# A change to a kernel

A Trainium2 kernel in Tile for eight cores. Each change is traced through the code before it is run; then its result is given, and at the end why.

## The inputs

From the reference program:

~~~python
kernel_name = 'mk_prb_d1_jaxref_r8_3ebd5c'
~~~

The reference program's inputs, by name, type and shape, before any split over the cores:

~~~text
L0_attn_hidden_states: bfloat16 [16, 512, 128]
L0_attn_Wq: bfloat16 [128, 128]
L0_attn_bq: bfloat16 [128]
L0_attn_Wk: bfloat16 [128, 128]
L0_attn_bk: bfloat16 [128]
L0_attn_Wv: bfloat16 [128, 128]
L0_attn_bv: bfloat16 [128]
L0_attn_Wo: bfloat16 [128, 128]
L0_attn_bo: bfloat16 [128]
L0_attn_rel_k: bfloat16 [41, 8]
L0_attn_rel_v: bfloat16 [41, 8]
L0_ffn_g1: bfloat16 [128]
L0_ffn_g2: bfloat16 [128]
L0_ffn_Wq: bfloat16 [128, 128]
L0_ffn_Wkc: bfloat16 [32, 128]
L0_ffn_Wvc: bfloat16 [32, 128]
L0_ffn_Wo: bfloat16 [128, 128]
L0_ffn_Wr: bfloat16 [8, 128]
L0_ffn_expert_bias: bfloat16 [8]
L0_ffn_sW1: bfloat16 [128, 128]
L0_ffn_sW2: bfloat16 [128, 128]
L0_ffn_sW3: bfloat16 [128, 128]
L0_ffn_eW1: bfloat16 [8, 128, 128]
L0_ffn_eW2: bfloat16 [8, 128, 128]
L0_ffn_eW3: bfloat16 [8, 128, 128]
~~~

## The kernel

This version passes the check below. Parts that the changes do not touch are left out, as marked.

~~~python
import numpy as np
import ml_dtypes
import concourse.tile as tile
import concourse.bass as bass
from concourse import mybir
F32 = mybir.dt.float32
F32R = mybir.dt.float32r
BF = mybir.dt.bfloat16
AF = mybir.ActivationFunctionType
OP = mybir.AluOpType
AX = mybir.AxisListType
BIG = 1e30
def input_shard_spec():
    return {"L0_attn_hidden_states": (("core_a", "core_b", "hbm"), None, None)}
def _consts():
    c = {}
    c["ident"] = np.eye(128)
    sel = np.zeros((128, 16, 32)); mr0 = np.zeros((128, 16, 32))
    for o in range(128):
        sel[o, o // 8, o % 8] = 1
        mr0[o, o // 8, 8:24] = 1
    c["sel"] = sel.reshape(128, 512); c["mr0"] = mr0.reshape(128, 512)
# ... lines 23 to 49 left out
    c["mbd"] = mbd.reshape(128, 32); c["seli"] = seli.reshape(128, 128)
    return c
def kernel(tc, ins, outs):
    nc = tc.nc
    V, A, G, T = nc.vector, nc.scalar, nc.gpsimd, nc.tensor
    def full(t):
        return t[tuple(slice(None) for _ in t.shape)]
    A_ = lambda n: full(ins["L0_attn_" + n])
    F_ = lambda n: full(ins["L0_ffn_" + n])
# ... lines 59 to 67 left out
    from contextlib import ExitStack
    RT32 = float(np.sqrt(32.0))
    with ExitStack() as es:
        P1 = es.enter_context(tc.sbuf_pool(name="p1", bufs=1))
        PA = es.enter_context(tc.sbuf_pool(name="pa", bufs=2))
        DP = es.enter_context(tc.tile_pool(name="dp", bufs=1, space=bass.MemoryType.DRAM))
        cur, kept = {}, {}
        def once(pool, shape, dt, name, **k):
            if name not in kept:
                kept[name] = pool.tile(shape, dt, name=name, **k)
            return kept[name]
        def ring(shape, dt=F32, name="S"):
            return cur["ps"].tile(shape, dt, name=name, tag="S", bufs=cur["nS"])
        def misc(shape, dt=F32, name="M"):
            return cur["ps"].tile(shape, dt, name=name, tag="M", bufs=cur["nM"])
        def avb(shape, name):
            return cur["ps"].tile(shape, F32, name=name, tag="AV", bufs=1)
        def mm(out, lhsT, rhs, start, stop=True, **k):
            T.matmul(out, lhsT=lhsT, rhs=rhs, start=start, stop=stop, skip_group_check=True, **k)
        cur.update(ps=es.enter_context(tc.psum_pool(name="ps", bufs=1)), nS=2, nM=3)
        def natural(t, b):
            return t[:, 512 * b:512 * b + 512].rearrange("d (p t) -> d t p", t=4)
        X = P1.tile([128, 8, 128], BF, name="X")
        for b in range(2):
            (nc.scalar if b else nc.sync).dma_start(out=X[:, 4 * b:4 * b + 4, :], in_=x[b].rearrange("(p q) e -> p q e", q=4))
        CF = P1.tile([128, 640], F32, name="CF")
        CB = P1.tile([128, w], BF, name="CB")
        C = {n: CB[:, offs[n][0]:offs[n][0] + offs[n][1]] for n in names}
        ID, IDF, MQ = C["ident"], CF[:, 0:128], CF[:, 128:640]
        def load(ap, shape, name, eng=nc.sync):
            t = P1.tile(shape, BF, name=name)
            eng.dma_start(out=t[:], in_=ap)
            return t
        nc.scalar.dma_start(out=CF[:], in_=cf_d[:, :])
        nc.scalar.dma_start(out=CB[:], in_=cb_d[:, :])
        fWq = load(F_("Wq"), [128, 128], "fWq")
        fWkc = load(F_("Wkc"), [32, 128], "fWkc")
        g12 = P1.tile([128, 2], BF, name="g12")
# ... lines 106 to 111 left out
        cols = P1.tile([128, 4], BF, name="cols")
# ... lines 113 to 120 left out
        bvb = P1.tile([128, 128], BF, name="bvb")
        nc.sync.dma_start(out=bvb[:], in_=A_("bv").partition_broadcast(128))
        rvb = P1.tile([128, 2, 8], BF, name="rvb")
        nc.sync.dma_start(out=rvb[:], in_=bass.AP(rvt, 0, [[0, 128], [320, 2], [1, 8]]))
        aWo = load(A_("Wo"), [128, 128], "aWo")
        bob = P1.tile([128, 128], BF, name="bob")
# ... lines 127 to 129 left out
        ebb = P1.tile([128, 8], BF, name="ebb")
        nc.sync.dma_start(out=ebb[:], in_=F_("expert_bias").partition_broadcast(128))
        Wn = {}
        for n in ("1", "3", "2"):
            t = P1.tile([128, 9, 128], BF, name="Wn" + n)
# ... lines 135 to 137 left out
        Qs = P1.tile([97, 4, 1024], BF, name="Qs", tag="u2")
        Ks = P1.tile([97, 1024], BF, name="Ks")
        wsrc = P1.tile([128, 512], BF, name="wsrc")
        V.memset(wsrc[:], 0.0)
        nc.gpsimd.dma_start(out=Ks[96:97, :], in_=rows_d[:, 0:1024])
        nc.gpsimd.dma_start(out=Qs[96:97, :, :].rearrange("p a b -> p (a b)"), in_=rows_d[:, 1024:5120])
        def warm(n, rhs):
            pj = ring([128, 512])
            for _ in range(n):
                mm(pj[:], wsrc[:, 0:128], rhs, True)
        warm(28, wsrc[:])
        neg = P1.tile([128, 16], F32, name="neg")
        G.memset(neg[:], -0.5)
        wup = P1.tile([128, 1], F32, name="wup")
        A.activation(out=wup[:], in_=neg[:, 0:1], func=AF.Exp)
        zf = P1.tile([128, 128], F32, name="zf")
        G.memset(zf[:], 0.0)
        G.memset(zf[:, 64:96], 1.0)
        VF = P1.tile([128, 2, 8, 128], F32R, name="VF", tag="u1")
        V.tensor_copy(out=VF[:, 0], in_=zf[:].unsqueeze(1).to_broadcast([128, 8, 128]))
        for s in range(4):
            V.tensor_copy(out=VF[:, 1, :, 32 * s:32 * s + 32],
                          in_=(zf[:, 64:96] if s == 3 else zf[:, 0:32]).unsqueeze(1).to_broadcast([128, 8, 32]))
        rkrep = P1.tile([41, 4, 32], BF, name="rkrep")
        TB = P1.tile([128, 4, 70], BF, name="TB")
        rwt = [P1.tile([128, 4, 4, 101], BF, name=f"rw{i}") for i in range(2)]
        NRS = 3
        rst = [P1.tile([128, 16 * 288 + 96], BF, name=f"rs{i}") for i in range(NRS)]
        st = P1.tile([128, 8, 6], F32, name="st")
        mv = P1.tile([128, 8, 2], F32, name="mv")
        vv = P1.tile([128, 2, 2, 4], F32, name="vv")
        nmr = P1.tile([128, 8], F32, name="nmr")
        xnb = P1.tile([128, 8, 128], BF, name="xnb", tag="xnb")
        nx = P1.tile([128, 8, 128], F32, name="nx")
        g12f = P1.tile([128, 2], F32, name="g12f")
        V.tensor_copy(out=g12f[:, 0:1], in_=g12[:, 0:1])
        nh = P1.tile([128, 1024], BF, name="nh")
        nl = P1.tile([128, 1024], BF, name="nl")
        xnT = P1.tile([128, 1024], BF, name="xnT")
        for b in range(2):
# ... lines 178 to 188 left out
            for t in range(4):
                V.tensor_scalar(out=nx[:, 4 * b + t, :], in0=X[:, 4 * b + t, :], scalar1=mv[:, 4 * b + t, 0:1],
                                scalar2=vv[:, b, 1, t:t + 1], op0=OP.subtract, op1=OP.mult)
                T.transpose(ptr[:, t, :], nx[:, 4 * b + t, :], IDF)
            A.activation(out=natural(nh, b), in_=ptr[:], func=AF.Identity, scale=g12f[:, 0:1])
            V.scalar_tensor_tensor(out=natural(nl, b), in0=ptr[:], scalar=g12f[:, 0:1], in1=natural(nh, b), op0=OP.mult, op1=OP.subtract)
        ptw = misc([128, 8, 128], BF)
        T.transpose(ptw[:, 0, :], fWq[:], ID)
        T.transpose(ptw[:, 1, 0:32], fWkc[:], ID[0:32, 0:32])
        T.transpose(ptw[:, 2, 0:32], fWvc[:], ID[0:32, 0:32])
        WqTr = P1.tile([128, 4, 3, 32], BF, name="WqTr")
        WkTr = P1.tile([128, 3, 32], BF, name="WkTr")
        WvfT = P1.tile([128, 32], BF, name="WvfT")
# ... lines 202 to 204 left out
        def fproj(b, h):
            cl = slice(512 * b, 512 * b + 512)
            wt = WkTr[:] if h < 0 else WqTr[:, h]
            dst = Ks[:, cl] if h < 0 else Qs[:, h, cl]
            lo = 32 if h < 0 else 64
            pq = misc([96, 512])
            mm(pq[:], wt.rearrange("p a b -> p (a b)"), nh[:, cl], True, False)
            mm(pq[:], wt.rearrange("p a b -> p (a b)"), nl[:, cl], False)
            A.copy(out=dst[0:96], in_=pq[:])
            V.tensor_tensor(out=dst[lo:lo + 32], in0=pq[lo:lo + 32], in1=dst[lo:lo + 32], op=OP.subtract)
        def fvals(b):
            pv = misc([128, 4, 32])
            for t in range(4):
                cl = slice(512 * b + t * 128, 512 * b + t * 128 + 128)
                mm(pv[:, t, :], nh[:, cl], WvfT[:], t == 0, False)
                mm(pv[:, t, :], nl[:, cl], WvfT[:], False)
            V.tensor_copy(out=VF[:, 0, 4 * b:4 * b + 4, 0:32], in_=pv[:])
            V.tensor_copy(out=VF[:, 1, 4 * b:4 * b + 4, 32:64], in_=pv[:])
# ... lines 223 to 225 left out
        WT = {n: P1.tile([128, 9, 128], BF, name="WT" + n) for n in ("1", "3", "2")}
        WofT = P1.tile([128, 128], F32, name="WofT")
        WrT = P1.tile([128, 8], BF, name="WrT")
        WvT = P1.tile([128, 128], BF, name="WvT")
        WoT = P1.tile([128, 128], BF, name="WoT")
        SELQ = P1.tile([128, 512], BF, name="SELQ")
        D = P1.tile([128, 1], F32, name="D")
        bqk = P1.tile([128, 8], F32, name="bqk")
        WqTx = P1.tile([128, 512], BF, name="WqTx")
        WkTx = P1.tile([128, 512], BF, name="WkTx")
        Qn = P1.tile([128, 2, 4, 512], BF, name="Qn")
        Kn = P1.tile([128, 2, 4, 512], BF, name="Kn")
        MT = P1.tile([128, 128 * 8], BF, name="MT")
        MR = P1.tile([128, 160], BF, name="MR")
        ML = P1.tile([128, 160], BF, name="ML")
        Va = P1.tile([128, 16, 17, 16], BF, name="Va")
        BV = P1.tile([128, 2, 16, 8], F32, name="BV")
        xn = nx
        RS = {}
        def late_memsets():
            with tc.issue_after(pw0.ins):
                late_memsets_()
# ... lines 248 to 262 left out
        def xnt(b):
            ptb = misc([128, 4, 128], BF)
            for t in range(4 * b, 4 * b + 4):
                A.activation(out=xnb[:, t, :], in_=X[:, t, :], func=AF.Identity, scale=vv[:, b, 0, t % 4:t % 4 + 1], bias=nmr[:, t:t + 1])
                T.transpose(ptb[:, t % 4, :], xnb[:, t, :], ID)
            A.copy(out=natural(xnT, b), in_=ptb[:])
        def selw():
            cf = P1.tile([128, 2], F32, name="cf_")
            V.tensor_copy(out=cf[:], in_=cols[:, 2:4])
            V.tensor_tensor(out=D[:], in0=cf[:, 0:1], in1=cf[:, 1:2], op=OP.subtract)
            V.scalar_tensor_tensor(out=SELQ[:], in0=C["mr0"], scalar=D[:], in1=C["sel"], op0=OP.mult, op1=OP.add)
            pwk = misc([128, 512])
            mm(pwk[:], aWk[:], C["sel"], True)
            A.copy(out=WkTx[:], in_=pwk[:])
            pwq = misc([128, 512])
            mm(pwq[:], aWq[:], SELQ[:], True)
            A.copy(out=WqTx[:], in_=pwq[:])
        def selb():
            pb = misc([128, 16])
            for hg in range(4):
                mm(pb[:, hg:hg + 1], SELQ[:, hg * 128:hg * 128 + 128], cols[:, 0:1], hg == 0)
            for hg in range(4):
                mm(pb[:, 4 + hg:5 + hg], C["sel"][:, hg * 128:hg * 128 + 128], cols[:, 1:2], False, False)
                mm(pb[:, 4 + hg:5 + hg], C["sel"][:, hg * 128:hg * 128 + 128], cols[:, 3:4], False)
            V.tensor_copy(out=bqk[:], in_=pb[:, 0:8])
        def qk(b, hg, k):
            pq = misc([128, 512])
            mm(pq[:], (WkTx if k else WqTx)[:, hg * 128:hg * 128 + 128], xnT[:, b * 512:b * 512 + 512], True)
            if k:
                V.scalar_tensor_tensor(out=Kn[:, b, hg, :], in0=pq[:], scalar=bqk[:, 4 + hg:5 + hg], in1=C["ind"], op0=OP.add, op1=OP.add)
            else:
                V.scalar_tensor_tensor(out=Qn[:, b, hg, :], in0=pq[:], scalar=bqk[:, hg:hg + 1], in1=MQ, op0=OP.add, op1=OP.mult)
        def reltabs():
            V.tensor_copy(out=rkrep[:, :, 0:8], in_=rk41[:].unsqueeze(1).to_broadcast([41, 4, 8]))
            pt_ = misc([128, 70])
            mm(pt_[:], rkrep[:].rearrange("p a b -> p (a b)"), C["ohk"][0:41, :], True)
            for g in range(4):
                V.tensor_copy(out=TB[32 * g:32 * g + 32, g, :], in_=pt_[32 * g:32 * g + 32, :])
# ... lines 301 to 303 left out
            ft = P1.tile([128, 4, 8], BF, name="ft")
            V.tensor_copy(out=ft[:], in_=pf_[:])
            fd = DP.tile([512, 8], BF, name="fd")
# ... lines 307 to 311 left out
        def wts1():
            p_ = misc([128, 4, 128], BF)
            T.transpose(p_[:, 0, :], aWv[:], ID)
            T.transpose(p_[:, 1, :], fWo[:], ID)
            T.transpose(p_[:, 2, :], aWo[:], ID)
            T.transpose(p_[:, 3, 0:8], fWr[:], ID[0:8, 0:8])
            V.tensor_copy(out=WvT[:], in_=p_[:, 0, :])
            V.tensor_copy(out=WofT[:], in_=p_[:, 1, :])
# ... lines 320 to 324 left out
        def vals(b):
            pvv = misc([128, 4, 128])
            for t in range(4):
                mm(pvv[:, t, :], xnT[:, (4 * b + t) * 128:(4 * b + t) * 128 + 128], WvT[:], t == 0)
            for v in range(2):
                V.tensor_tensor(out=Va[:, 8 * b + v:8 * b + 8:2, 0:16, 0:8], in0=pvv[:].rearrange("p t (h d) -> p t h d", d=8),
                                in1=BV[:, v].unsqueeze(1).to_broadcast([128, 4, 16, 8]), op=OP.add)
        def near(b, hg, qt):
            u = 4 * b + hg
            rw = rwt[u % 2]
            pr_ = misc([128, 280])
            mm(pr_[:], Qn[:, b, hg, qt * 128:qt * 128 + 128], TB[:].rearrange("p a b -> p (a b)"), True)
            (A.copy if u < 2 else V.tensor_copy)(out=rw[:, qt, :, 0:70], in_=pr_[:].rearrange("p (a b) -> p a b", a=4))
            if qt == 3:
                rd = once(DP, [128, 1616], BF, f"rd{u}")
                nc.sync.dma_start(out=rd[:], in_=rw[:].rearrange("p a b c -> p (a b c)"))
                rs = RS[u] = rst[u % NRS]
                rsv = rs[:, 0:16 * 288].rearrange("p (a c) -> p a c", c=288)
                for i in range(4):
                    src = bass.AP(rd[:].tensor, 32 * i * 1616 + 31, [[1615, 32], [101, 16], [1, 70]])
                    nc.sync.dma_start(out=rsv[32 * i:32 * i + 32, :, 96 + 32 * i + 13:96 + 32 * i + 83], in_=src)
        def moew(n, lo, hi):
            pa = misc([128, 8, 128], BF)
            for e in range(lo, hi):
                T.transpose(pa[:, e - lo, :], Wn[n][:, e, :], ID)
            A.copy(out=WT[n][:, lo:hi, :], in_=pa[:, 0:hi - lo, :])
        from functools import partial as F
        qcs, cms = {}, {}
        cpad = [P1.tile([128, 4, 4, 32], BF, name=f"cpad{i}") for i in range(2)]
        subs = {}
        def sub_a(u, g):
            b, hg = u // 4, u % 4
            if g == 0:
                cms[u] = PA.tile([128, 4, 4], F32, name="cm")
            s = subs[u, g] = misc([128, 4, 96])
            for qt in range(4):
                q0 = qt * 128
                lo = min(max(q0 - 32, 0), 320)
                mm(s[:, qt, :], Qn[32 * g:32 * g + 32, b, hg, q0:q0 + 128], Kn[32 * g:32 * g + 32, b, hg, lo:lo + 192:2], qt == 0, False)
        def sub_b(u, g):
            rs, s = RS[u], subs[u, g]
            for qt in range(4):
                q0 = qt * 128
                lo = min(max(q0 - 32, 0), 320)
                k0, k1 = max(q0 - 32, 0), min(q0 + 160, 512)
                base = (qt * 4 + g) * 288 + 96 + k0 - q0 + 32
                mm(s[:, qt, (k0 - lo) // 2:(k1 - lo) // 2], ID, rs[:, base:base + k1 - k0:2], False)
            V.tensor_reduce(out=cms[u][:, :, g], in_=s[:], axis=AX.X, op=OP.max)
        def set_c(u, off):
            b, hg = u // 4, u % 4
            cp = cpad[u % 2]
            V.tensor_scalar(out=cp[:, :, :, 24], in0=cms[u][:], scalar1=-1.0, scalar2=-off, op0=OP.mult, op1=OP.add)
            pc_ = misc([128, 4, 128])
            for qt in range(4):
                mm(pc_[:, qt, :], cp[:, qt].rearrange("p a b -> p (a b)"), ID, qt == 0)
            qc = qcs[u] = PA.tile([128, 512], BF, name="qc")
            V.tensor_tensor(out=qc[:], in0=pc_[:].rearrange("p a b -> p (a b)"), in1=Qn[:, b, hg, :], op=OP.add)
        pre = [F(fproj, 0, 2), F(fproj, 0, 3), F(xnt, 0), selw, selb, F(qk, 0, 0, 0), late_memsets, reltabs]
        pre += [F(near, 0, 0, qt) for qt in range(4)] + [F(fproj, 1, h) for h in (-1, 0, 1)] + [F(fvals, 1)] + [F(fproj, 1, h) for h in (2, 3)]
        pre += [F(qk, 0, 0, 1), F(qk, 0, 1, 0)] + [F(near, 0, 1, qt) for qt in range(4)] + [F(qk, 0, 1, 1), wts1, F(vals, 0)]
        pre += [F(f, 0, g) for g in range(4) for f in (sub_a, sub_b)] + [F(set_c, 0, 60.0), F(qk, 0, 2, 0), F(qk, 0, 2, 1)]
        class Filler:
            def __init__(self, items, slots):
                self.items, self.n, self.k, self.done = items, slots, 0, 0
            def __call__(self):
                self.k += 1
                upto = min(len(self.items), -(-len(self.items) * self.k // (self.n - 2)))
                while self.done < upto:
                    self.items[self.done]()
                    self.done += 1
        OA = P1.tile([128, 8, 4, 32], F32, name="OA")
        RR = P1.tile([128, 160], F32, name="RR")
        def ffn_out(b, pr, po):
            pe_ = PA.tile([128, 512], F32, name="pe_")
            V.tensor_copy(out=pe_[:], in_=po[:])
            pt3 = misc([128, 4, 128])
            for t in range(4):
                T.transpose(pt3[:, t, :], pe_[:, t:512:4], IDF)
            rl = RR[:, 128 + 16 * b + 8 * pr:136 + 16 * b + 8 * pr].rearrange("p (t h) -> p t h", t=4)
            V.reciprocal(out=rl, in_=pt3[:, :, 64:128:32])
            V.tensor_tensor(out=OA[:, 4 * b:4 * b + 4, 2 * pr:2 * pr + 2, :],
                            in0=pt3[:, :, 0:64].rearrange("p t (h d) -> p t h d", h=2),
                            in1=rl.unsqueeze(3).to_broadcast([128, 4, 2, 32]), op=OP.mult)
        fill = Filler(pre, 16)
        for b in range(2):
            for pr in range(2):
                po = avb([128, 512], "po")
                for kt in range(4):
                    s = ring([128, 2, 512])
                    for j in range(2):
                        h = 2 * pr + j
                        mm(s[:, j, :], Ks[:, b * 512 + kt * 128:b * 512 + kt * 128 + 128], Qs[:, h, b * 512:b * 512 + 512], True)
                    p = PA.tile([128, 2, 512], F32R, name="pfx", tag="pt", bufs=6)
                    A.activation(out=p[:], in_=s[:], func=AF.Exp, scale=1.0 / RT32)
                    for j in range(2):
                        mm(po[:], VF[:, j, b * 4 + kt, :], p[:, j, :], kt == 0 and j == 0, kt == 3 and j == 1)
                    fill()
                ffn_out(b, pr, po)
        X2 = OA[:].rearrange("p t h d -> p t (h d)")
        ss = P1.tile([128, 2, 8], F32, name="ss")
        junk = P1.tile([128, 128], F32, name="junk")
        lg = P1.tile([128, 8, 8], F32, name="lg")
        tk = P1.tile([128, 8, 8], F32, name="tk")
        CBR = {}
        OTs = {}
        def res_a(b):
            po2 = misc([128, 4, 128])
            for t in range(4):
                T.transpose(po2[:, t, :], OA[:, 4 * b + t].rearrange("p h d -> p (h d)"), IDF)
            OT = PA.tile([128, 4, 128], F32, name="OT", tag="pe_")
            A.copy(out=OT[:], in_=po2[:])
            OTs[b] = OT
        def res_b(b):
            OT = OTs[b]
# ... lines 439 to 452 left out
        def res2_a(b):
            cl = slice(512 * b, 512 * b + 512)
            pt2 = misc([128, 4, 128])
            for t in range(4):
                T.transpose(pt2[:, t, :], nx[:, 4 * b + t, :], IDF)
            p2 = pt2[:].rearrange("p a b -> p (a b)")
            A.activation(out=nh[:, cl], in_=p2, func=AF.Identity, scale=g12f[:, 1:2])
            V.scalar_tensor_tensor(out=nl[:, cl], in0=p2, scalar=g12f[:, 1:2], in1=nh[:, cl], op0=OP.mult, op1=OP.subtract)
        def res2_b(b):
            pl = misc([128, 4, 8])
            for t in range(4):
                tok = slice(512 * b + 128 * t, 512 * b + 128 * t + 128)
                mm(pl[:, t, :], nh[:, tok], WrT[:], t == 0, False)
                mm(pl[:, t, :], nl[:, tok], WrT[:], False)
            V.tensor_tensor(out=lg[:, 4 * b:4 * b + 4, :], in0=pl[:], in1=ebb[:].unsqueeze(1).to_broadcast([128, 4, 8]), op=OP.add)
            for t in range(4 * b, 4 * b + 4):
                V.max(out=tk[:, t, :], in_=lg[:, t, :])
        rts = {}
        def route_a():
# ... lines 472 to 474 left out
            V.tensor_tensor(out=rt[:, 0], in0=lg[:], in1=t1b, op=OP.subtract)
            A.activation(out=rt[:, 1], in_=rt[:, 0], func=AF.Exp)
            rz = once(P1, [128, 6, 8], F32, "rz")
            V.tensor_tensor(out=rz[:, 1, :].unsqueeze(2), in0=tk[:, :, 1:2], in1=tk[:, :, 0:1], op=OP.subtract)
            A.activation(out=rz[:, 1, :], in_=rz[:, 1, :], func=AF.Exp)
            V.tensor_reduce(out=rz[:, 0, :], in_=rt[:, 1], axis=AX.X, op=OP.add)
            V.reciprocal(out=rz[:, 0, :], in_=rz[:, 0, :])
            V.scalar_tensor_tensor(out=rz[:, 1, :], in0=rz[:, 1, :], scalar=-1.0, in1=rz[:, 0, :], op0=OP.add, op1=OP.mult)
            A.activation(out=rz[:, 1, :], in_=rz[:, 1, :], func=AF.Exp)
            V.tensor_scalar(out=rz[:, 2, :], in0=rz[:, 1, :], scalar1=1.0, scalar2=None, op0=OP.add)
            V.reciprocal(out=rz[:, 2, :], in_=rz[:, 2, :])
# ... lines 486 to 494 left out
        def route_b():
            cmb = rts["cmb"]
            pc = misc([64, 128], BF)
            T.transpose(pc[:], cmb[:], ID)
            cmT = once(P1, [64, 128], BF, "cmT")
            V.tensor_copy(out=cmT[:], in_=pc[:])
            cd = once(DP, [64, 128], BF, "cd")
            nc.sync.dma_start(out=cd[:], in_=cmT[:])
            for b in range(2):
                cbr = once(P1, [128, 8, 512], BF, f"CBR{b}", tag=f"u{b + 1}")
                nc.sync.dma_start(out=cbr[:], in_=cd[:].rearrange("(e t) q -> e (t q)", e=8)[:, b * 512:b * 512 + 512].partition_broadcast(128))
                CBR[b] = cbr
        def xbias():
            G.tensor_tensor(out=X2[:], in0=X2[:], in1=X[:], op=OP.add)
            G.tensor_tensor(out=X2[:], in0=X2[:], in1=bob[:].unsqueeze(1).to_broadcast([128, 8, 128]), op=OP.add)
        ob = P1.tile([128, 8, 128], BF, name="ob", tag="xnb")
        PD = P1.tile([128, 4, 16, 168], BF, name="PD")
        xes, ats = {}, {}
        def unit(u, plan, delay=False):
            b, hg = u // 4, u % 4
            qc, rs = qcs[u], RS[u]
            xt = avb([128, 512], "xt")
            def av(kt, pt):
                n1 = 128 * (kt + 1)
                for v, q0, q1 in ((1, 0, n1), (0, n1, 512)):
                    for g in range(4):
                        h = 4 * hg + g
                        if q1 > q0:
                            mm(xt[32 * g:32 * g + 32, q0:q1], Va[:, 2 * (4 * b + kt) + v, h:h + 2, :].rearrange("p a b -> p (a b)"),
                               pt[:, g, q0:q1], kt == 0 and v == 1, False, tile_position=(0, 32 * g))
            def hot():
                for g in range(4):
                    mm(xt[32 * g:32 * g + 32, :], wsrc[:, 0:32], wsrc[:], False, False, tile_position=(0, 32 * g))
            def keep(kt, pt):
                q0 = max(0, kt * 128 - 20)
                q1 = min(512, kt * 128 + 148)
                G.tensor_copy(out=PD[:, kt, 4 * hg:4 * hg + 4, q0 - kt * 128 + 20:q1 - kt * 128 + 20], in_=pt[:, :, q0:q1])
            prev, pts = None, []
            for kt in range(4):
                pl = plan[kt]
                pt = PA.tile([128, 4, 512], BF, name="pt", tag="pt", bufs=6)
                for f in pl.get("R", []):
                    f()
                ss_ = [ring([128, 2, 512]) for _ in range(2)]
                for g in range(4):
                    mm(ss_[g // 2][:, g % 2, :], Kn[32 * g:32 * g + 32, b, hg, kt * 128:kt * 128 + 128], qc[32 * g:32 * g + 32, :], True, False)
                for gp in range(2):
                    s = ss_[gp]
                    for j in range(2):
                        g = 2 * gp + j
                        def rel(qt, c, q0, q1):
                            base = (qt * 4 + g) * 288 + 96 + c
                            mm(s[:, j, qt * 128 + q0:qt * 128 + q1], rs[:, base:base + 128], ID[:, q0:q1], False)
                        rel(kt, 32, 0, 128)
                        if kt < 3:
                            rel(kt + 1, -96, 0, 32)
                        if kt > 0:
                            rel(kt - 1, 160, 108, 128)
                    A.activation(out=pt[:, 2 * gp:2 * gp + 2, :], in_=s[:], func=AF.Exp)
                if not delay:
                    keep(kt, pt)
                for f in pl.get("F", []):
                    f()
                if prev is not None:
                    av(*prev)
                for f in pl.get("C", []):
                    f()
                prev = (kt, pt)
                pts.append(prev)
            if delay:
                for p in pts:
                    keep(*p)
            last = prev
            def finish():
                av(*last)
                if hg == 0:
                    xes[b] = PA.tile([128, 4, 512], BF, name="xe")
                V.tensor_copy(out=xes[b][:, hg, :], in_=xt[:])
            return finish
        def tail(b, qt):
            st_ = {}
            t_ = 4 * b + qt
            def band():
                bd = misc([128, 16, 32])
                first = [True] * 4
                sets = [(qt, 20 + 4 * (8 * i + jj), i, jj, MT, 124 - 4 * (8 * i + jj)) for jj in range(8) for i in range(4)]
                l = [(qt - 1, 148 + 4 * jj, 0, jj, ML, 124 - 4 * jj - 108) for jj in range(0, 5)] if qt > 0 else []
                r = [(qt + 1, 4 * (jj - 3), 3, jj, MR, 124 - 4 * (24 + jj)) for jj in range(3, 8)] if qt < 3 else []
                for k in range(5):
                    sets += l[k:k + 1] + r[k:k + 1]
                for kt, col, i, jj, mt, s0 in sets:
                    mm(bd[32 * i:32 * i + 32, :, 4 * jj:4 * jj + 4], mt[:, 8 * s0:8 * s0 + 32], PD[:, kt, :, col:col + 4],
                       first[i], False, tile_position=(0, 32 * i))
                    first[i] = False
                u4 = st_["u4"] = PA.tile([128, 16, 32], BF, name="u4", tag="u4", bufs=4)
                V.tensor_tensor(out=u4[:], in0=bd[:], in1=C["mbd"].unsqueeze(1).to_broadcast([128, 16, 32]), op=OP.mult)
            def comp():
                u4 = st_["u4"]
                xc = misc([128, 4, 128])
                for i in range(4):
                    for g in range(4):
                        mm(xc[32 * g:32 * g + 32, :, 32 * i:32 * i + 32], C["seli"][:, 32 * i:32 * i + 32],
                           u4[:, g:16:4, :], i == 0, False, tile_position=(0, 32 * g))
                xf = st_["xf"] = PA.tile([128, 4, 128], BF, name="xf")
                V.tensor_tensor(out=xf[:], in0=xc[:], in1=xes[b][:, :, qt * 128:qt * 128 + 128], op=OP.add)
            def norm():
                xf = st_["xf"]
                pn = misc([128, 16, 32], BF)
                for hg in range(4):
                    T.transpose(pn[:, 4 * hg:4 * hg + 4, :].rearrange("p a b -> p (a b)"), xf[:, hg, :], ID)
                ra = RR[:, 16 * t_:16 * t_ + 16]
                V.reciprocal(out=ra, in_=pn[:, :, 8])
                an = st_["an"] = PA.tile([128, 16, 8], BF, name="an")
                V.tensor_tensor(out=an[:], in0=pn[:, :, 0:8], in1=ra.unsqueeze(2).to_broadcast([128, 16, 8]), op=OP.mult)
            def back():
                pa_ = misc([128, 128], BF)
                T.transpose(pa_[:], st_["an"][:].rearrange("p a b -> p (a b)"), ID)
                if qt == 0:
                    ats[b] = PA.tile([128, 512], BF, name="aT")
                (A.copy if b else V.tensor_copy)(out=ats[b][:, 128 * qt:128 * qt + 128], in_=pa_[:])
            def wo():
                pw_ = misc([128, 128])
                mm(pw_[:], ats[b][:, qt:512:4], WoT[:], True)
                V.tensor_tensor(out=X2[:, t_, :], in0=pw_[:], in1=X2[:, t_, :], op=OP.add)
            return [band, comp, norm, back, wo]
        def mix(*lists):
            keyed = [((i + 0.5) / len(l), k, f) for k, l in enumerate(lists) for i, f in enumerate(l)]
            return [f for _, _, f in sorted(keyed, key=lambda t: (t[0], t[1]))]
        def gather(lo, hi, pool, tag):
            n = (hi - lo) * 128
            every = pool.tile([128, 8, n], BF, name="every", tag=tag, **({"bufs": 6} if tag == "pt" else {}))
            with tc.collective(replica_groups=[list(range(8))], shared_outs=[every[:]], sems=1) as cc:
                (recv,) = cc.sems
                cc.remote_dma_broadcast_einops(every[:], ob[:, lo:hi, :].rearrange("p t e -> p (t e)"), remote_sem=recv,
                                               repeat="R p f -> S p R f")
                cc.wait_inc(recv, 16, acquire=[every[:]])
            b, q = lo // 4, lo % 4
            dst = full(outs[0]).rearrange("(r b) (p q) e -> b p r (q e)", b=2, q=4)[b][:, :, q * 128:q * 128 + n]
            for k, eng in ((0, nc.sync), (1, nc.scalar if hi == 8 else nc.sync)):
                eng.dma_start(out=dst[:, 4 * k:4 * k + 4, :], in_=every[:, 4 * k:4 * k + 4, :])
        t0 = [tail(0, qt) for qt in range(4)]
        extra = {0: {1: [F(res_a, 0)], 2: [F(res_b, 0)], 3: [F(xnt, 1)]},
                 1: {0: [F(res_a, 1)], 1: [F(res_b, 1), xbias], 2: [F(vals, 1)], 3: [F(res2_a, 0)]},
# ... lines 638 to 644 left out
        with tc.manual_schedule(engines={mybir.EngineType.PE}):
            for u in range(8):
# ... lines 647 to 654 left out
                if u < 7:
# ... lines 656 to 658 left out
                    plan[3]["F"] += [F(set_c, u + 1, 60.0)]
                for k, fs in extra.get(u, {}).items():
                    plan[k]["F"] += fs
                if u < 5:
                    plan[3]["F"] += [F(qk, (u + 3) // 4, (u + 3) % 4, 0), F(qk, (u + 3) // 4, (u + 3) % 4, 1)]
                fin = unit(u, plan, u == 4)
            fin()
        for n in ("1", "3", "2"):
            moew(n, 8, 9)
        def moe(pieces, items, deep=False):
            groups = ((8,), (0, 1), (2, 3), (4, 5), (6, 7))
            units = [(p, es) for p in pieces for es in groups]
            fill = Filler(items, len(units) + 1)
            pms, pend = {}, []
            def down(p, es, h):
                b, t0_ = p
                if es == groups[0]:
                    pms[p] = avb([128, 2, 128], "pm") if t0_ == 0 else misc([128, 2, 128])
                pm = pms[p]
                for j, e in enumerate(es):
                    for t in range(2):
                        mm(pm[:, t, :], h[:, j, t * 128:t * 128 + 128], WT["2"][:, e, :], e == 8 and t == 0, e == 7)
                if es == groups[-1]:
                    V.tensor_tensor(out=ob[:, 4 * b + t0_:4 * b + t0_ + 2, :], in0=pm[:], in1=X2[:, 4 * b + t0_:4 * b + t0_ + 2, :], op=OP.add)
            for k, (p, es) in enumerate(units):
                b, t0_ = p
                n = len(es)
                tok = slice(b * 512 + t0_ * 128, b * 512 + t0_ * 128 + 256)
                if deep and k % 3 == 2:
                    a_, b_ = misc([128, 2, 256]), misc([128, 2, 256])
                    a_, b_ = a_[:, 0:n], b_[:, 0:n]
                else:
                    ab = ring([128, 2, 2, 256])
                    a_, b_ = ab[:, 0, 0:n], ab[:, 1, 0:n]
                for j, e in enumerate(es):
                    mm(a_[:, j, :], WT["1"][:, e, :], nh[:, tok], j == 0)
                for j, e in enumerate(es):
                    mm(b_[:, j, :], WT["3"][:, e, :], nh[:, tok], j == 0)
                hm = PA.tile([128, 4, 2, 256], BF, name="hm", tag="pt", bufs=6)
                sa, h = hm[:, 0, 0:n], hm[:, 1, 0:n]
                A.activation(out=sa, in_=a_, func=AF.Silu)
                if n == 2 and (not deep or es in ((0, 1), (4, 5))):
                    A.copy(out=hm[:, 3], in_=b_)
                    b_ = hm[:, 3]
                V.tensor_tensor(out=h, in0=b_, in1=sa, op=OP.mult)
                if n == 2:
                    h2 = hm[:, 2]
                    (G if not deep and es == (0, 1) else V).tensor_tensor(
                        out=h2, in0=h, in1=CBR[b][:, es[0]:es[0] + 2, t0_ * 128:t0_ * 128 + 256], op=OP.mult)
                    h = h2
                pend.append((p, es, h))
                fill()
                if len(pend) > 2 + deep:
                    down(*pend.pop(0))
            for x in pend:
                down(*x)
        def exact_ffn(b, pr):
            cl = slice(512 * b, 512 * b + 512)
            V.memset(Ks[96:97, cl], 1.0)
            VX = PA.tile([128, 2, 4, 128], F32R, name="VX", tag="pt", bufs=6)
            QX = PA.tile([97, 4, 512], BF, name="QX", tag="pt", bufs=6)
            V.tensor_copy(out=VX[:, 0], in_=zf[:].unsqueeze(1).to_broadcast([128, 4, 128]))
            for s in range(4):
                V.tensor_copy(out=VX[:, 1, :, 32 * s:32 * s + 32],
                              in_=(zf[:, 64:96] if s == 3 else zf[:, 0:32]).unsqueeze(1).to_broadcast([128, 4, 32]))
            pv = misc([128, 4, 32])
            for t in range(4):
                c2 = slice(512 * b + t * 128, 512 * b + t * 128 + 128)
                mm(pv[:, t, :], nh[:, c2], WvfT[:], t == 0, False)
                mm(pv[:, t, :], nl[:, c2], WvfT[:], False)
            V.tensor_copy(out=VX[:, 0, :, 0:32], in_=pv[:])
            V.tensor_copy(out=VX[:, 1, :, 32:64], in_=pv[:])
            cp = cpad[0]
            for j in range(2):
                pq = misc([96, 512])
                wt = WqTr[:, 2 * pr + j].rearrange("p a b -> p (a b)")
                mm(pq[:], wt, nh[:, cl], True, False)
                mm(pq[:], wt, nl[:, cl], False)
                A.copy(out=QX[0:96, j, :], in_=pq[:])
                V.tensor_tensor(out=QX[64:96, j, :], in0=pq[64:96], in1=QX[64:96, j, :], op=OP.subtract)
                pc_ = misc([97, 4, 128])
                for t in range(4):
                    s = misc([128, 512])
                    mm(s[:], QX[0:96, j, 128 * t:128 * t + 128], Ks[0:96, cl], True)
                    mx = PA.tile([128, 1], F32, name="mx")
                    V.tensor_reduce(out=mx[:], in_=s[:], axis=AX.X, op=OP.max)
                    V.tensor_scalar(out=cp[:, t, 3, 24:25], in0=mx[:], scalar1=-1.0, scalar2=None, op0=OP.mult)
                    mm(pc_[:, t, :], cp[:, t].rearrange("p a b -> p (a b)")[:, 24:121], ID, t == 0)
                V.tensor_copy(out=QX[96:97, j, :], in_=pc_[96:97].rearrange("p a b -> p (a b)"))
            po = avb([128, 512], "po")
            for kt in range(4):
                s = ring([128, 2, 512])
                for j in range(2):
                    mm(s[:, j, :], Ks[:, b * 512 + kt * 128:b * 512 + kt * 128 + 128], QX[:, j, :], True)
                p = PA.tile([128, 2, 512], F32R, name="pfx", tag="pt", bufs=6)
                A.activation(out=p[:], in_=s[:], func=AF.Exp, scale=1.0 / RT32)
                for j in range(2):
                    mm(po[:], VX[:, j, kt, :], p[:, j, :], kt == 0 and j == 0, kt == 3 and j == 1)
            ffn_out(b, pr, po)
        def exact_c(u):
            b, hg = u // 4, u % 4
            for qt in range(4):
                near(b, hg, qt)
            rs = RS[u]
            cms[u] = PA.tile([128, 4, 4], F32, name="cm")
            for qt in range(4):
                for g in range(4):
                    s = misc([128, 512])
                    q0 = qt * 128
                    k0, k1 = max(q0 - 32, 0), min(q0 + 160, 512)
                    base = (qt * 4 + g) * 288 + 96 + k0 - q0 + 32
                    mm(s[:], Qn[32 * g:32 * g + 32, b, hg, q0:q0 + 128], Kn[32 * g:32 * g + 32, b, hg, :], True, False)
                    mm(s[:, k0:k1], ID, rs[:, base:base + k1 - k0], False)
                    V.tensor_reduce(out=cms[u][:, qt, g:g + 1], in_=s[:], axis=AX.X, op=OP.max)
            set_c(u, 0.0)
        def exact():
            for b in range(2):
                cl = slice(512 * b, 512 * b + 512)
                ptr = misc([128, 4, 128])
                for t in range(4):
                    V.tensor_scalar(out=nx[:, 4 * b + t, :], in0=X[:, 4 * b + t, :], scalar1=mv[:, 4 * b + t, 0:1],
                                    scalar2=vv[:, b, 1, t:t + 1], op0=OP.subtract, op1=OP.mult)
                    T.transpose(ptr[:, t, :], nx[:, 4 * b + t, :], IDF)
                A.activation(out=natural(nh, b), in_=ptr[:], func=AF.Identity, scale=g12f[:, 0:1])
                V.scalar_tensor_tensor(out=natural(nl, b), in0=ptr[:], scalar=g12f[:, 0:1], in1=natural(nh, b), op0=OP.mult, op1=OP.subtract)
            for i in range(2):
                V.memset(cpad[i][:], 0.0)
            for b in range(2):
                for pr in range(2):
                    exact_ffn(b, pr)
            V.memset(cpad[0][:], 0.0)
            for t in range(8):
                V.tensor_scalar(out=xn[:, t, :], in0=X[:, t, :], scalar1=mv[:, t, 0:1], scalar2=vv[:, t // 4, 0, t % 4:t % 4 + 1],
                                op0=OP.subtract, op1=OP.mult)
            for b in range(2):
                res_a(b)
                res_b(b)
            xbias()
            for b in range(2):
                res2_a(b)
                res2_b(b)
            route_a()
            route_b()
            for u in range(8):
                exact_c(u)
                unit(u, [{}] * 4)()
                if u % 4 == 3:
                    for fs in zip(*[tail(u // 4, qt) for qt in range(4)]):
                        for f in fs:
                            f()
            moe([(0, 0), (0, 2)], [])
        def unsafe():
            ok = P1.tile([128, 160], F32, name="ok")
            cnt = P1.tile([128, 1], F32, name="cnt")
            V.tensor_scalar(out=ok[:], in0=RR[:], scalar1=1e-35, scalar2=None, op0=OP.is_gt)
            V.scalar_tensor_tensor(out=ok[:], in0=RR[:], scalar=1e28, in1=ok[:], op0=OP.is_lt, op1=OP.mult, accum_out=cnt[:])
            pk = misc([1, 1])
            mm(pk[:], cnt[:], zf[:, 64:65], True)
            flag = P1.tile([1, 1], mybir.dt.int32, name="flag")
            V.tensor_scalar(out=flag[:], in0=pk[:], scalar1=-1.0, scalar2=160.0 * 128, op0=OP.mult, op1=OP.add)
            return nc.values_load(flag[0:1, 0:1], min_val=0, max_val=160 * 128)
        tails = [tail(1, qt) for qt in range(4)]
        with tc.manual_schedule(engines={mybir.EngineType.PE}):
            moe([(0, 0), (0, 2)], mix(tails[0], tails[1], tails[2], tails[3]))
        with tc.If(unsafe() > 0, preferred_fallthrough_block=False):
            exact()
        gather(0, 4, P1, "u1")
        with tc.manual_schedule(engines={mybir.EngineType.PE}):
            moe([(1, 0), (1, 2)], [], True)
        gather(4, 6, PA, "pt")
        gather(6, 8, PA, "pt")
~~~

## The check

Each version is built for the chip and then run in the instruction-level simulator with its race detector on. The run must end, and the outputs must be finite and agree with the reference within bounds. A version can fail by a data race, a semaphore race, a deadlock, NaN or inf, wrong values, a read of memory that it has not written, or a refusal by the build. The simulator fills memory that was never written with NaN and refuses most reads of bytes that still belong to an earlier tile. Tile gives a tile its slot at its first write; tiles of one tag take their slots in the order in which the code first writes them, while other ready work may be reordered; a deadlock over slots is found when the kernel is built.

## Change 1, to the kernel above

~~~diff
--- before.py
+++ after.py
@@ -84,7 +84,7 @@
             return cur["ps"].tile(shape, F32, name=name, tag="AV", bufs=1)
         def mm(out, lhsT, rhs, start, stop=True, **k):
             T.matmul(out, lhsT=lhsT, rhs=rhs, start=start, stop=stop, skip_group_check=True, **k)
-        cur.update(ps=es.enter_context(tc.psum_pool(name="ps", bufs=1)), nS=2, nM=3)
+        cur.update(ps=es.enter_context(tc.psum_pool(name="ps", bufs=1)), nS=5, nM=2)
         def natural(t, b):
             return t[:, 512 * b:512 * b + 512].rearrange("d (p t) -> d t p", t=4)
         X = P1.tile([128, 8, 128], BF, name="X")
@@ -410,12 +410,12 @@
             for pr in range(2):
                 po = avb([128, 512], "po")
                 for kt in range(4):
-                    s = ring([128, 2, 512])
+                    p = PA.tile([128, 2, 512], F32R, name="pfx", tag="pt", bufs=6)
                     for j in range(2):
                         h = 2 * pr + j
-                        mm(s[:, j, :], Ks[:, b * 512 + kt * 128:b * 512 + kt * 128 + 128], Qs[:, h, b * 512:b * 512 + 512], True)
-                    p = PA.tile([128, 2, 512], F32R, name="pfx", tag="pt", bufs=6)
-                    A.activation(out=p[:], in_=s[:], func=AF.Exp, scale=1.0 / RT32)
+                        s = ring([128, 512])
+                        mm(s[:], Ks[:, b * 512 + kt * 128:b * 512 + kt * 128 + 128], Qs[:, h, b * 512:b * 512 + 512], True)
+                        A.activation(out=p[:, j, :], in_=s[:], func=AF.Exp, scale=1.0 / RT32)
                     for j in range(2):
                         mm(po[:], VF[:, j, b * 4 + kt, :], p[:, j, :], kt == 0 and j == 0, kt == 3 and j == 1)
                     fill()
@@ -535,22 +535,20 @@
                 pt = PA.tile([128, 4, 512], BF, name="pt", tag="pt", bufs=6)
                 for f in pl.get("R", []):
                     f()
-                ss_ = [ring([128, 2, 512]) for _ in range(2)]
+                ss_ = [ring([128, 512]) for _ in range(4)]
                 for g in range(4):
-                    mm(ss_[g // 2][:, g % 2, :], Kn[32 * g:32 * g + 32, b, hg, kt * 128:kt * 128 + 128], qc[32 * g:32 * g + 32, :], True, False)
-                for gp in range(2):
-                    s = ss_[gp]
-                    for j in range(2):
-                        g = 2 * gp + j
-                        def rel(qt, c, q0, q1):
-                            base = (qt * 4 + g) * 288 + 96 + c
-                            mm(s[:, j, qt * 128 + q0:qt * 128 + q1], rs[:, base:base + 128], ID[:, q0:q1], False)
-                        rel(kt, 32, 0, 128)
-                        if kt < 3:
-                            rel(kt + 1, -96, 0, 32)
-                        if kt > 0:
-                            rel(kt - 1, 160, 108, 128)
-                    A.activation(out=pt[:, 2 * gp:2 * gp + 2, :], in_=s[:], func=AF.Exp)
+                    mm(ss_[g][:], Kn[32 * g:32 * g + 32, b, hg, kt * 128:kt * 128 + 128], qc[32 * g:32 * g + 32, :], True, False)
+                for g in range(4):
+                    s = ss_[g]
+                    def rel(qt, c, q0, q1):
+                        base = (qt * 4 + g) * 288 + 96 + c
+                        mm(s[:, qt * 128 + q0:qt * 128 + q1], rs[:, base:base + 128], ID[:, q0:q1], False)
+                    rel(kt, 32, 0, 128)
+                    if kt < 3:
+                        rel(kt + 1, -96, 0, 32)
+                    if kt > 0:
+                        rel(kt - 1, 160, 108, 128)
+                    A.activation(out=pt[:, g, :], in_=s[:], func=AF.Exp)
                 if not delay:
                     keep(kt, pt)
                 for f in pl.get("F", []):
@@ -684,12 +682,7 @@
                 b, t0_ = p
                 n = len(es)
                 tok = slice(b * 512 + t0_ * 128, b * 512 + t0_ * 128 + 256)
-                if deep and k % 3 == 2:
-                    a_, b_ = misc([128, 2, 256]), misc([128, 2, 256])
-                    a_, b_ = a_[:, 0:n], b_[:, 0:n]
-                else:
-                    ab = ring([128, 2, 2, 256])
-                    a_, b_ = ab[:, 0, 0:n], ab[:, 1, 0:n]
+                a_, b_ = ring([128, 2, 256])[:, 0:n], ring([128, 2, 256])[:, 0:n]
                 for j, e in enumerate(es):
                     mm(a_[:, j, :], WT["1"][:, e, :], nh[:, tok], j == 0)
                 for j, e in enumerate(es):
@@ -747,11 +740,11 @@
                 V.tensor_copy(out=QX[96:97, j, :], in_=pc_[96:97].rearrange("p a b -> p (a b)"))
             po = avb([128, 512], "po")
             for kt in range(4):
-                s = ring([128, 2, 512])
+                p = PA.tile([128, 2, 512], F32R, name="pfx", tag="pt", bufs=6)
                 for j in range(2):
-                    mm(s[:, j, :], Ks[:, b * 512 + kt * 128:b * 512 + kt * 128 + 128], QX[:, j, :], True)
-                p = PA.tile([128, 2, 512], F32R, name="pfx", tag="pt", bufs=6)
-                A.activation(out=p[:], in_=s[:], func=AF.Exp, scale=1.0 / RT32)
+                    s = ring([128, 512])
+                    mm(s[:], Ks[:, b * 512 + kt * 128:b * 512 + kt * 128 + 128], QX[:, j, :], True)
+                    A.activation(out=p[:, j, :], in_=s[:], func=AF.Exp, scale=1.0 / RT32)
                 for j in range(2):
                     mm(po[:], VX[:, j, kt, :], p[:, j, :], kt == 0 and j == 0, kt == 3 and j == 1)
             ffn_out(b, pr, po)
~~~

### Trace

1. Hunks in order.
 - `nS=5, nM=2` (were 2 and 3): the slot counts of PSUM tags "S" and "M".
 - FFN attention: one `[128, 2, 512]` ring tile and one Exp per `kt` become two `[128, 512]` tiles and two Exps into `p[:, j, :]`. `p` is named earlier.
 - `unit`: two two-bank tiles become four one-bank tiles `ss_[0..3]`, with four Exps into `pt[:, g, :]`.
 - `moe`: `a_` and `b_` are always separate `[128, 2, 256]` ring tiles. The branch that put them in "M" for `deep and k % 3 == 2` is gone.
 - `exact_ffn`: as in the FFN hunk.

2. PSUM space. The Trainium skill's PSUM page gives 8 banks of 2 KiB per partition. Before: "S" 2 × 4 KiB = 4 banks, "M" 3, "AV" 1, in all 8. After, the printed ring shapes are `[128, 512]` F32 (`warm`, attention, `unit`) and `[128, 2, 256]` F32, each 2048 bytes, or one bank. That is 5 + 2 + 1 = 8. The largest "M" tiles, `[128, 4, 128]` F32 and `[128, 8, 128]` BF, are 2048 bytes. The sum closes exactly, as far as the printed lines go. No printed ring request still asks for two banks.

3. FFN attention, first trip (b=0, pr=0, kt=0). For j=0, h=0, `s` takes one S slot, its matmul starts with True and writes all 512 columns, and Exp writes `p[:, 0, :]`. j=1 uses the next slot and writes `p[:, 1, :]`. Then `mm(po[:], VF[:, j, b * 4 + kt, :], p[:, j, :], ...)` reads both halves. Middle trip kt=2: tiles five and six of this pair; the sixth needs the slot of an earlier tile, which that tile's own Exp releases. Last trip kt=3 writes tiles seven and eight. Is any half of `p` unwritten? j runs over 0 and 1 and each Exp covers 512 columns, so none is. Does naming `p` before `s` change slots? `p` takes its slot at the first Exp, and within tag "pt" the first writes keep their order. Nothing else comes between.

4. `unit`, kt=0. Four matmuls with K=32 at rows 0, 32, 64, 96 write `ss_[0]` to `ss_[3]`, each with start True. Can two row tiles hit one bank together? The PSUM page warns that different row tiles may not write one bank at once. Each g has its own bank here: formerly `ss_[g // 2][:, g % 2, :]`, whose two halves were banks too, and now one tile per g. That closes the four starting writes.

5. Accumulation. For g, `rel(kt, 32, 0, 128)` writes columns `kt*128` to `kt*128+128`; with kt=0, `rel(1, -96, 0, 32)` writes 128:160. With kt=2, `rel(3, ...)` writes 384:416 and `rel(1, 160, 108, 128)` writes 236:256. With kt=3 only the first and the backward call run. All pass start False onto columns that the start=True matmul of the same tile wrote in full, so they add. The clear in `ss_[g]` covers only that bank, hence no other g loses its bits. The closure `rel` takes `s` and `g` of the current trip because it is called at once. `pt[:, g, :]` for g = 0..3 covers all of `pt`, which `keep` and `av` then read.

6. Five S slots with four tiles per `kt`, PE in code order. kt=0 takes four; kt=1's `ss_[0]` takes the fifth; `ss_[1]` to `ss_[3]` need the first three of kt=0. Those are released by Exp g=0, 1, 2, whose inputs are PE instructions issued before. kt=3 of one unit and kt=0 of the next follow the same rule. ACT needs `pt` slots: six, and slots are freed by `av` and `keep`. With `delay` (u=4), four `pt` tiles stay until the end of the unit, as the unchanged code requires, so two remain. No edge returns from an Exp to a later PE instruction.

7. `moe`. `a_, b_ = ring(...)[:, 0:n], ring(...)[:, 0:n]`: a 2 KiB bank each, first written in order a then b. For es=(8,), n=1: written and read `[128, 1, 256]`. For n=2, j=0 starts and j=1 passes False on columns 256:512, whose bits the j=0 start cleared, so it overwrites. Both halves are written before Silu reads. `b_` is read either by `A.copy(out=hm[:, 3], in_=b_)` or by the VectorE multiply, with `sa` in SBUF, so only one PSUM input. Two S slots per unit out of five: unit k=2 reuses one slot of k=0, which Silu or the b reader frees. Both readers depend only on earlier matmuls and on `hm`. `hm` has six slots and `pend` holds at most four, counting the newest with `deep`, so its slots do not close a cycle.

8. Do two M slots suffice? In non-deep `moe`, `pms[(0, 2)]` is a misc tile, first written when `pend` exceeds 2, at k=7, by `down` of unit 5, and kept until the end. The items are 20 over `Filler(items, 11)`, so ceil(20k/9): call 8 runs up to 18 and call 9 ends at 20. After k=7 each tail item (`band`, `comp`, `norm`, `back`, `wo`) takes one misc tile that a VectorE or ScalarE instruction of the same item frees. Held: pm plus one, two in all. In deep mode pm of (1, 2) is the only misc tile, since the branch with two more is removed.

9. `exact_ffn`: `pc_` is named before `s`, but first written after the first `s`. Order: pq, s0, pc_, s1, s2, s3. pq's readers (`A.copy` and the subtract) free it without needing `pc_`. At s1, `pc_` and s1 are live: two. s0's reader is the max before `pc_`'s matmul. The copy from `pc_[96:97]` ends it, so j=1 starts afresh. `exact_c` holds one `s` at a time, then `pc_` of `set_c`.

10. `sub_a` and `sub_b`: `subs[u, g]` is held from the first to the second. In `pre` they are adjacent, so one is held; the other items of `pre` take one misc tile at a time, and `selw` copies `pwk` out before `pwq` is written. In the unit phase, the lines that place them in `plan` are left out. With one sub tile held, each printed item between (`qk`, `near`, `set_c`, `res_a`, tail steps) needs one more, which makes two. Two sub tiles held across another misc item would deadlock with PE in fixed order; no printed line shows that. `set_c(u + 1)` in `plan[3]["F"]` needs all four `sub_b` results by then.

11. Collisions between engines: each S or M tile occupies its own bank and Tile orders accesses within a tile and across slot reuse. A PE write into `ss_[2]` beside an Exp of `ss_[1]` touches different banks. The new outputs, `p[:, j, :]` in F32R and `pt[:, g, :]` in BF, are SBUF slices legal for ScalarE. The moves add no wait, clear or semaphore of their own.

12. Weighing: space closes at eight banks, values are the same sums, and every printed tile pattern needs at most two M slots and gets its S slots back from earlier work. The riskiest access is the second live misc tile beside `pms[(0, 2)]` and beside `subs[u, g]`; for the former, the one-tile tail items close it. What remains is a possible slot deadlock in the unprinted plan lines. The forecast is a pass.

Verdict before the run: it passes the check (chance of passing: 79 in 100).

### Result

The version deadlocked.

~~~text
concourse.bass_interp.DeadlockException: Deadlock detected!
Tile every_6337 (needed by I-6339, InstRemoteDMABroadcastHostgenTriggerAnt from kernel.py::624) is waiting for a slot of tag 'u1' of pool 'p1' (bufs=1); all of that tag's slots are held by CBR0_1757.
Tile xf_2989 (needed by I-2990, InstTensorTensor from kernel.py::597) is waiting for a slot of tag 'xf' (without tag= or offset=, a tile's tag is its name) of pool 'pa' (bufs=2); all of that tag's slots are held by xf_2940, xf_2970.
Tile M_3024 (needed by I-3025, InstMatmult from kernel.py::602) is waiting for a slot of tag 'M' (without tag= or offset=, a tile's tag is its name) of pool 'ps' (bufs=2); all of that tag's slots are held by M_2972, M_3005.
If the tiles on a line above must be live at the same time, raise bufs= for their tag or give some of them another tag.
Core 0, ins I-3023, InstTensorTensor from kernel.py::597 deadlocked waiting for instruction I-2990, InstTensorTensor from kernel.py::597 to start in instruction I-3023
Core 0, ins I-3026, InstMatmult from kernel.py::602 deadlocked waiting for instruction I-3025, InstMatmult from kernel.py::602 to start in instruction I-3026
Core 0, ins I-3027, InstMatmult from kernel.py::602 deadlocked waiting for instruction I-3025, InstMatmult from kernel.py::602 to start in instruction I-3027
Core 0, ins I-3029, InstReciprocal from kernel.py::604 deadlocked waiting for instruction I-3027, InstMatmult from kernel.py::602 to complete in instruction I-3029
Core 0, ins I-3029, InstReciprocal from kernel.py::604 deadlocked waiting for instruction I-3026, InstMatmult from kernel.py::602 to complete in instruction I-3029
Core 0, ins I-3029, InstReciprocal from kernel.py::604 deadlocked waiting for instruction I-3028, InstMatm
~~~

## Trying a fix

`comp`'s add (line 597, I-2990) waits for `xf`, whose two slots hold xf_2940 and xf_2970. The transpose I-3025 (line 602, `norm`) waits for M_3024; M_2972 and M_3005 hold both M slots. `mix` runs four `comp`s before `norm` 0. `comp` 2 and 3 keep their `xc` until `xf` frees, and only `norm` 0 frees it: three M slots are needed, and `nM=2` leaves two. CBR0 and `every` wait downstream; the message is cut. The same circle awaits `norm` 2 and 3 over two `an` slots before `back` 0, and both awaits the `zip` in `exact`. A repair must drain `xf` and `an` by pairs of tails; that needs no SBUF or PSUM. `wo` reads `ats[b][:, qt:512:4]`, columns from every `back`, so it must follow every `back`.

~~~diff
--- before.py
+++ after.py
@@ -619,4 +619,6 @@
             keyed = [((i + 0.5) / len(l), k, f) for k, l in enumerate(lists) for i, f in enumerate(l)]
             return [f for _, _, f in sorted(keyed, key=lambda t: (t[0], t[1]))]
+        def paired(ts):
+            return mix(ts[0][:4], ts[1][:4]) + mix(ts[2][:4], ts[3][:4]) + [t[4] for t in ts]
         def gather(lo, hi, pool, tag):
             n = (hi - lo) * 128
@@ -797,7 +799,6 @@
                 unit(u, [{}] * 4)()
                 if u % 4 == 3:
-                    for fs in zip(*[tail(u // 4, qt) for qt in range(4)]):
-                        for f in fs:
-                            f()
+                    for f in paired([tail(u // 4, qt) for qt in range(4)]):
+                        f()
             moe([(0, 0), (0, 2)], [])
         def unsafe():
@@ -813,5 +814,5 @@
         tails = [tail(1, qt) for qt in range(4)]
         with tc.manual_schedule(engines={mybir.EngineType.PE}):
-            moe([(0, 0), (0, 2)], mix(tails[0], tails[1], tails[2], tails[3]))
+            moe([(0, 0), (0, 2)], paired(tails))
         with tc.If(unsafe() > 0, preferred_fallthrough_block=False):
             exact()
~~~

Two `comp`s fill the two `xf` slots and free their M tiles before `norm` 0 needs one; `an` follows the same pattern with `back`. The items stay 20, and the sixteen before `wo` end at call 7, ahead of the M tile for `pms[(0, 2)]`. No space is added. All `back`s of a batch precede its `wo`s. The risk is a further fault in `exact` or the deep `moe` that this one hid; the printed lines show none. Chance of passing: 85 in 100.

The patched version passed the check.

The patch cures the fault: the pairs let `norm` and `back` free `xf` and `an` in time. It keeps the whole change and gives up the overlap of four tails, and no run was on a chip. "only `norm` 0 frees it" is too narrow: `norm` 1 frees the other `xf` slot, though its M tile comes after `norm` 0's. CBR0 does not wait for a slot either: it holds the `u1` slot that `every` waits for. "A repair must drain `xf` and `an` by pairs of tails" is too strict: draining them one tail at a time, or more `xf` and `an` slots where SBUF has room, breaks the circle too. Where the tails of `t0` are placed is left out of the print; that they get their slots rests on the runs alone. The `an` circle and the hunk in `exact` were not tested alone.

## Why change 1 failed

The message gives the rule: a tile waits until a slot of its tag is released, here by a read that itself needs a slot of the reduced tag. Before the change the third M slot went to `pn`, so `norm` 0 could run while two `xc` tiles waited for `xf`; the same slot served `back` 0 while two `pn` tiles waited for `an`. `nM=3` covered both.

On a chip. The build stops while the instructions are being ordered, so no program exists and nothing reaches a chip.

The trace in hindsight. Step 8 went wrong: each tail item "takes one misc tile that a VectorE or ScalarE instruction of the same item frees". For `comp` the freeing add writes `xf`, and for `norm` the freeing multiply writes `an`; both come from `PA` with its two slots, which the step did not count. It also looked only at the items after k=7. The comps and norms run in calls 2 to 5, before any pm is in M.

"Held: pm plus one, two in all" holds after k=7, where the last two `wo` items remain, so it does not show that two M slots suffice. Step 12's "every printed tile pattern needs at most two M slots" is false, and the step sent the remaining risk to unprinted plan lines. Step 9 visited `exact_ffn` and `exact_c` but not the `zip` over tails in `exact()`. The PSUM sum of step 2 and the Filler counts of step 8 recount correctly.

To carry over. When a change lowers a tag's slot count, run interleaved stage lists in their real order and, for each instruction that should free a slot, check whether its own output waits for a slot of another tag that only a later user of the reduced tag frees.
